# Expert-combine stage of the audio tower: three-copy layout of the combine weights and output bias, and per-unit waits for the final expert accumulation

A Trainium2 kernel in raw Bass, reviewed for correctness before it was run.

## The reference

~~~python
import numpy as np
import jax
import jax.numpy as jnp
def _softmax(x, axis=-1):
    return jax.nn.softmax(x, axis=axis)
def _gelu(x):
    return jax.nn.gelu(x, approximate=True)
def _silu(x):
    return jax.nn.silu(x)
def _sigmoid(x):
    return jax.nn.sigmoid(x)
def _layernorm(x, axis=-1, eps=1e-05):
    m = jnp.mean(x, axis=axis, keepdims=True)
    v = jnp.var(x, axis=axis, keepdims=True)
    return (x - m) / jnp.sqrt(v + eps)
def _scatter_add(tgt, idx, src, axis=0):
    return tgt.at[idx].add(src)
def _segment_sum(src, seg, n):
    return jax.ops.segment_sum(src, seg, n)
kernel_name = 'mk_audio_tower_d1_tok_audfeat512_r4_6a5901'
def setup_inputs(seed: int=0):
    np.random.seed(seed)
    _w = jnp.asarray
    def _rec_inputs():
        import jax
        import jax.numpy as jnp
        _rk = jax.random.key(seed)
        x = 7.22013e-05 + 1.00017 * jax.random.normal(jax.random.fold_in(_rk, 1), (64, 750, 32), jnp.float32)
        return x
    x = _rec_inputs()
    def _L0_tok_setup():
        import jax, jax.numpy as jnp
        import numpy as np
        PATCH_LEN = 16
        PATCH_STRIDE = 8
        D_MODEL = 128
        N_FEATURES = 32
        key = jax.random.key(seed)
        k_x, k_w, k_b = jax.random.split(key, 3)
        x = jax.random.normal(k_x, (64, 1024, N_FEATURES), dtype=jnp.float32)
        in_dim = PATCH_LEN * N_FEATURES
        bound = 1.0 / np.sqrt(in_dim)
        W = jax.random.uniform(k_w, (D_MODEL, in_dim), dtype=jnp.float32, minval=-bound, maxval=bound)
        b = jax.random.uniform(k_b, (D_MODEL,), dtype=jnp.float32, minval=-bound, maxval=bound)
        return {'x': x, 'W': W, 'b': b}
    _L0_tok_all = _L0_tok_setup()
    _L0_tok_in = {k: v for k, v in _L0_tok_all.items() if k in ('W', 'b')}
    del _L0_tok_all
    def _L0_attn_setup():
        import jax, jax.numpy as jnp
        import numpy as np
        DIM = 128
        HEADS = 8
        DIM_HEAD = 64
        INNER = HEADS * DIM_HEAD
        LN_EPS = 1e-05
        key = jax.random.key(seed)
        ks = jax.random.split(key, 6)
        b, n = (2, 512)
        x = jax.random.normal(ks[0], (b, n, DIM), dtype=jnp.float32)
        w_qkv = jax.random.normal(ks[1], (3 * INNER, DIM), dtype=jnp.float32) * DIM ** (-0.5)
        reattn_w = jax.random.normal(ks[2], (HEADS, HEADS), dtype=jnp.float32)
        ln_g = jnp.ones((HEADS,), dtype=jnp.float32)
        ln_b = jnp.zeros((HEADS,), dtype=jnp.float32)
        w_out = jax.random.normal(ks[3], (DIM, INNER), dtype=jnp.float32) * INNER ** (-0.5)
        b_out = jnp.zeros((DIM,), dtype=jnp.float32)
        return {'x': x, 'w_qkv': w_qkv, 'reattn_w': reattn_w, 'ln_g': ln_g, 'ln_b': ln_b, 'w_out': w_out, 'b_out': b_out}
    _L0_attn_all = _L0_attn_setup()
    _L0_attn_in = {k: v for k, v in _L0_attn_all.items() if k in ('w_qkv', 'reattn_w', 'ln_g', 'ln_b', 'w_out', 'b_out')}
    del _L0_attn_all
    def _L0_ffn_setup():
        import jax, jax.numpy as jnp
        import numpy as np
        B, S, H, E, K, DF, SH = (8, 1024, 128, 8, 2, 128, 128)
        key = jax.random.key(seed)
        ks = jax.random.split(key, 10)
        n = lambda i, shape, sc: jax.random.normal(ks[i], shape, jnp.float32) * sc
        return {'hidden_states': n(0, (B, S, H), 1.0), 'gate_w': n(1, (E, H), 0.05), 'w1': n(2, (E, H, DF), 0.05), 'b1': n(3, (E, DF), 0.01), 'w2': n(4, (E, DF, H), 0.05), 'b2': n(5, (E, H), 0.01), 'sw1': n(6, (H, SH), 0.05), 'sb1': n(7, (SH,), 0.01), 'sw2': n(8, (SH, H), 0.05), 'sb2': n(9, (H,), 0.01)}
    _L0_ffn_all = _L0_ffn_setup()
    _L0_ffn_in = {k: v for k, v in _L0_ffn_all.items() if k in ('gate_w', 'w1', 'b1', 'w2', 'b2', 'sw1', 'sb1', 'sw2', 'sb2')}
    del _L0_ffn_all
    return {'x': x, 'L0_tok_W': _L0_tok_in['W'], 'L0_tok_b': _L0_tok_in['b'], 'L0_attn_w_qkv': _L0_attn_in['w_qkv'], 'L0_attn_reattn_w': _L0_attn_in['reattn_w'], 'L0_attn_ln_g': _L0_attn_in['ln_g'], 'L0_attn_ln_b': _L0_attn_in['ln_b'], 'L0_attn_w_out': _L0_attn_in['w_out'], 'L0_attn_b_out': _L0_attn_in['b_out'], 'L0_ffn_gate_w': _L0_ffn_in['gate_w'], 'L0_ffn_w1': _L0_ffn_in['w1'], 'L0_ffn_b1': _L0_ffn_in['b1'], 'L0_ffn_w2': _L0_ffn_in['w2'], 'L0_ffn_b2': _L0_ffn_in['b2'], 'L0_ffn_sw1': _L0_ffn_in['sw1'], 'L0_ffn_sb1': _L0_ffn_in['sb1'], 'L0_ffn_sw2': _L0_ffn_in['sw2'], 'L0_ffn_sb2': _L0_ffn_in['sb2']}
def reference(x, L0_tok_W, L0_tok_b, L0_attn_w_qkv, L0_attn_reattn_w, L0_attn_ln_g, L0_attn_ln_b, L0_attn_w_out, L0_attn_b_out, L0_ffn_gate_w, L0_ffn_w1, L0_ffn_b1, L0_ffn_w2, L0_ffn_b2, L0_ffn_sw1, L0_ffn_sb1, L0_ffn_sw2, L0_ffn_sb2):
    import jax
    import jax.numpy as jnp
    def _L0_tok_ref(x, W, b):
        import jax, jax.numpy as jnp
        import numpy as np
        PATCH_LEN = 16
        PATCH_STRIDE = 8
        D_MODEL = 128
        N_FEATURES = 32
        B, T, C = x.shape
        n_patches = (T - PATCH_LEN) // PATCH_STRIDE + 1
        idx = jnp.arange(n_patches)[:, None] * PATCH_STRIDE + jnp.arange(PATCH_LEN)[None, :]
        patches = x[:, idx, :]
        patches = patches.reshape(B, n_patches, PATCH_LEN * C)
        return jnp.einsum('bpf,df->bpd', patches, W) + b
    def _L0_attn_ref(x, w_qkv, reattn_w, ln_g, ln_b, w_out, b_out):
        import jax, jax.numpy as jnp
        import numpy as np
        DIM = 128
        HEADS = 8
        DIM_HEAD = 64
        INNER = HEADS * DIM_HEAD
        LN_EPS = 1e-05
        b, n, _ = x.shape
        scale = DIM_HEAD ** (-0.5)
        qkv = x @ w_qkv.T
        q, k, v = jnp.split(qkv, 3, axis=-1)
        split_heads = lambda t: t.reshape(b, n, HEADS, DIM_HEAD).transpose(0, 2, 1, 3)
        q, k, v = (split_heads(q), split_heads(k), split_heads(v))
        dots = jnp.einsum('bhid,bhjd->bhij', q, k) * scale
        attn = jax.nn.softmax(dots, axis=-1)
        attn = jnp.einsum('bhij,hg->bgij', attn, reattn_w)
        a = attn.transpose(0, 2, 3, 1)
        mu = jnp.mean(a, axis=-1, keepdims=True)
        var = jnp.mean((a - mu) ** 2, axis=-1, keepdims=True)
        a = (a - mu) * jax.lax.rsqrt(var + LN_EPS) * ln_g + ln_b
        attn = a.transpose(0, 3, 1, 2)
        out = jnp.einsum('bhij,bhjd->bhid', attn, v)
        out = out.transpose(0, 2, 1, 3).reshape(b, n, INNER)
        out = out @ w_out.T + b_out
        return out
    def _L0_ffn_ref(hidden_states, gate_w, w1, b1, w2, b2, sw1, sb1, sw2, sb2):
        import jax, jax.numpy as jnp
        import numpy as np
        B, S, H, E, K, DF, SH = (8, 1024, 128, 8, 2, 128, 128)
        x = hidden_states
        xf = x.reshape(-1, x.shape[-1])
        T = xf.shape[0]
        scores = jax.nn.softmax(xf @ gate_w.T, axis=-1)
        topk_w, topk_i = jax.lax.top_k(scores, K)
        topk_w = topk_w / (topk_w.sum(-1, keepdims=True) + 1e-20)
        combine = jnp.zeros((T, E), xf.dtype).at[jnp.arange(T)[:, None], topk_i].add(topk_w)
        h1 = jax.nn.relu(jnp.einsum('th,ehf->tef', xf, w1) + b1)
        eo = jnp.einsum('tef,efh->teh', h1, w2) + b2
        y = jnp.einsum('te,teh->th', combine, eo)
        shared = jax.nn.relu(xf @ sw1 + sb1) @ sw2 + sb2
        return (y + shared).reshape(x.shape)
    h = _L0_tok_ref(x, L0_tok_W, L0_tok_b)
    h = h + _L0_attn_ref(_layernorm(h, axis=-1), L0_attn_w_qkv, L0_attn_reattn_w, L0_attn_ln_g, L0_attn_ln_b, L0_attn_w_out, L0_attn_b_out)
    h = h + _L0_ffn_ref(_layernorm(h, axis=-1), L0_ffn_gate_w, L0_ffn_w1, L0_ffn_b1, L0_ffn_w2, L0_ffn_b2, L0_ffn_sw1, L0_ffn_sb1, L0_ffn_sw2, L0_ffn_sb2)
    return h
_drawn_inputs = setup_inputs
def setup_inputs(seed=0):
    import zlib
    import numpy as np
    out = dict(_drawn_inputs(seed))
    spreads = {'L0_attn_ln_g': (1.0, 0.2), 'L0_attn_ln_b': (0.0, 0.1), 'L0_attn_b_out': (0.0, 0.8)}
    factors = {'L0_ffn_gate_w': 5.303,
     'L0_ffn_w1': 5.563,
     'L0_ffn_b1': 54.571,
     'L0_ffn_w2': 4.56,
     'L0_ffn_b2': 64.0,
     'L0_ffn_sw1': 4.157,
     'L0_ffn_sb1': 60.003,
     'L0_ffn_sw2': 3.426,
     'L0_ffn_sb2': 64.0}
    for name, (base, spread) in spreads.items():
        noise = np.random.default_rng([zlib.crc32(name.encode()), seed]).standard_normal(out[name].shape)
        drawn = base * np.exp(spread * noise) if base else spread * noise
        out[name] = jnp.asarray(drawn.astype(out[name].dtype))
    for name, factor in factors.items():
        out[name] = (out[name] * factor).astype(out[name].dtype)
    return out
~~~

## The kernel before

This version passed the check below.

Parts that the change does not touch are left out, as marked.

~~~python
from contextlib import ExitStack
import numpy as np
import concourse.bass as bass
from concourse import mybir
F32 = mybir.dt.float32
F32R = mybir.dt.float32r
ALU = mybir.AluOpType
ACT = mybir.ActivationFunctionType
AX_X = mybir.AxisListType.X
B, T, C = 64, 750, 32
PATCH, STRIDE = 16, 8
D = 128
N = (T - PATCH) // STRIDE + 1
HEADS, DH = 8, 64
E = 8
SLOTS = 4
NG = B // SLOTS
W = SLOTS * N
NS = 96
PAIRS = STRIDE * C
NP2 = N + 1
KT = PATCH * C // D
IC = 16
CHUNKS = 6
STARTS = [0, 15, 30, 46, 61, 76]
HALF = CHUNKS // 2
LN_EPS = 1e-5
N_ROUTE = 18
BEHIND = {"dots": 0, "max": 0, "exa": 0, "exb": 0, "inv": 0, "mix": 1, "sq": 1, "rstd": 1, "scale": 1,
          "av": 2, "ev": 2}
STEPS = [
    ("dots", 0), "Z0", ("max", 0), "Z1", "Z2", "Z3", "Z4", "C0", ("mix", 0), ("exa", 0), ("sq", 0), "C1", "C2",
    ("exb", 0), ("inv", 0), ("av", 0), ("ev", 0), "Z5", "C3", "C4", ("dots", 1), "C5", "H0", ("rstd", 0),
    ("scale", 0), "Z6", ("max", 1), "Z7", "H2", "Z8", "C6", "C7", "H1", "H4", "H3", ("av", 1), "V2", "XE",
    ("ev", 1), "XO", ("exa", 1), ("mix", 1), ("exb", 1), "YF", ("sq", 1), "OP", "shift", ("rstd", 1), ("scale", 1),
    ("inv", 1), "TK", "TH2", ("dots", 2), ("max", 2), ("exa", 2), "TH", "NH2", ("mix", 2), ("exb", 2), ("av", 2),
    ("ev", 2), "NH", ("sq", 2), "V3", "TX2", ("dots", 3), ("max", 3), "TX", ("rstd", 2), ("inv", 2), "RT", "V0",
    "Y0", ("scale", 2), "Y1", "XS", "Y2", ("exa", 3), "Y3", "R2", "Y4", "OT", ("mix", 3), "Y5", "R3", ("sq", 3),
    "Y6", "BS", ("exb", 3), ("av", 3), ("rstd", 3), "Y7", "V1", ("inv", 3), "CT", ("ev", 3), ("scale", 3),
]
LAG = {"XE": 1, "XO": 1, "TK": 1, "TH": 1, "NH": 1, "TX": 1, "BS": 1, "V0": 1, "V1": 1, "V2": 0, "V3": 0,
       "OP": -1, "TH2": -1, "NH2": -1, "TX2": -1, "RT": -1, "R2": -1, "R3": -1, "CT": -1, "YF": -2, "OT": -2,
       "shift": 0}
LAG.update({f"Y{h}": 1 for h in range(HEADS)})
LAG.update({f"Z{e}": -2 for e in range(E + 1)})
LAG.update({f"C{e}": -2 for e in range(E)})
LAG.update({f"H{k}": -2 for k in range(E // 2 + 1)})
LAG["XS"] = 1
NO_FILL = ("shift", "NH", "NH2", "R2", "R3", "XS", "H0", "H1", "H2", "H3", "H4")
FILLS = [step for step in STEPS if isinstance(step, str) and step not in NO_FILL]
UNITS_BY_POOL = ("H0", "H2", "H4")
UNITS = ("H0", "H1", "H2", "H3", "H4")
NBANK = 3
BANK = {step: n % NBANK for n, step in enumerate(FILLS)}
BANK.update({"pT": 2, "pB": 0, "pA0": 2, "pA1": 1, "pV": 2, "pO": 1, "pM": 2})
LAYOUT = ("pT", "pB", "pA0", "pA1", "prepW", "pV", "prepX", "pO", "pM", "prepE")
SETUP_START = ["XE", "XO", "pT", "pB", "TK", "pA0", "TH", "pA1", "prepW", "NH", "pV", "TX", "pO", "prepX"]
SPLIT_STEPS = ["pT", "pA0", "pA1", "pV", "pO"]
FIRST, STEADY, END = -1, 2, NG - 2
LAST = NG + 2
def exists(n, count):
    return not isinstance(n, int) or 0 <= n < count
def present(step, G):
    if isinstance(step, tuple):
        kind, s = step
        return exists(SLOTS * G + s - BEHIND[kind], B)
# ... lines 67 to 75 left out
ORDERS_END = [[
# ... lines 77 to 90 left out
]]
def order(G):
    if isinstance(G, int) and G == 0:
        return ORDER_0
# ... lines 95 to 97 left out
SETUP = SETUP_START + [step for step in STEPS if present(step, FIRST) and step not in SETUP_START]
SETUP[SETUP.index("Y5"):SETUP.index("Y5")] = ["pM"]
SETUP += ["prepE"]
TAIL = [(step, G) for G in range(END, LAST) for step in order(G) if present(step, G)]
# ... lines 102 to 116 left out
def audio_tower(nc, x, tok_W, tok_b, w_qkv, reattn_w, ln_g, ln_b, w_out, b_out, gate_w, w1, b1, w2, b2,
                sw1, sb1, sw2, sb2, ident_dram, rev_dram, out):
    with ExitStack() as ctx:
        def sb(name, shape, dt=F32):
            return ctx.enter_context(nc.sbuf_tensor(name, shape, dt))
        def split(name, shape):
            return sb(name + "_hi", shape, F32R), sb(name + "_lo", shape, F32R)
        def sem(name):
            return ctx.enter_context(nc.semaphore(name))
        ps_dots = ctx.enter_context(nc.psum_tensor("ps_dots", [128, 2, 512], F32))
        ps_mix = ctx.enter_context(nc.psum_tensor("ps_mix", [128, 2, 512], F32))
        ps_av = ctx.enter_context(nc.psum_tensor("ps_av", [128, 512], F32))
        ps_fill = [ctx.enter_context(nc.psum_tensor(f"ps_fill{k}", [128, 512], F32)) for k in range(NBANK)]
        ident = sb("ident", [128, 128])
        rev = sb("rev", [N, SLOTS, E])
        eps = sb("eps", [128, SLOTS])
        ones = sb("ones", [128, SLOTS])
        scratch = sb("scratch", [N, 1])
        minus_half = sb("minus_half", [128, SLOTS])
        qkv = sb("qkv", [128, 12, 128])
        vecs = sb("vecs", [12, 128])
        gate_nat = sb("gate_nat", [E, 128])
        b2_sb = sb("b2_sb", [E, 128])
        lng = sb("lng", [128, HEADS])
        lnb = sb("lnb", [128, HEADS])
        mixw = sb("mixw", [128, HEADS])
        mixmean = sb("mixmean", [128, 2])
        mixc = sb("mixc", [128, HEADS])
        diag16 = sb("diag16", [128, IC])
        mixk = sb("mixk", [128, HEADS, IC])
        tokT = split("tokT", [128, KT, 128])
        woT_split = split("woT_split", [128, 4, 128])
        wvT = split("wvT", [128, 4, 128])
        A = split("A", [128, HEADS, 128])
        M = sb("M", [128, 128])
        vecT = sb("vecT", [128, 32])
        w2_split = split("w2_split", [128, E + 1, 128])
        w1_split = split("w1_split", [128, E + 1, 128])
        gateT = split("gateT", [128, E])
        pick = sb("pick", [64, E, 128], F32R)
        b2_both = sb("b2_both", [64, 128], F32R)
        b2_low = sb("b2_low", [E, 128], F32R)
        xin = sb("xin", [NS, SLOTS, PAIRS])
        xe = split("xe", [128, SLOTS, NP2])
        xo = split("xo", [128, SLOTS, NP2])
        hT = sb("hT", [128, SLOTS, N])
        hT_old = sb("hT_old", [128, SLOTS, N])
        stats = [sb(f"stats{k}", [N, SLOTS, 6]) for k in range(2)]
        mv = [sb(f"mv{k}", [N, SLOTS, 2]) for k in range(2)]
        vare = [sb(f"vare{k}", [N, SLOTS]) for k in range(2)]
        rstd = [sb(f"rstd{k}", [N, SLOTS]) for k in range(2)]
        xn = [sb(f"xn{k}", [NS, SLOTS, 128]) for k in range(2)]
        xT = sb("xT", [128, W + NS - N])
        xT_split = split("xT_split", [128, W])
# ... lines 171 to 190 left out
        logit = sb("logit", [N, SLOTS, E])
        shift_l = sb("shift_l", [N, SLOTS, E])
        exl = sb("exl", [N, SLOTS, E])
        key1 = sb("key1", [N, SLOTS, E])
        hot1 = sb("hot1", [N, SLOTS, E])
        rest = sb("rest", [N, SLOTS, E])
        key2 = sb("key2", [N, SLOTS, E])
        hot2 = sb("hot2", [N, SLOTS, E])
        top = sb("top", [N, 8, SLOTS])
        combine = sb("combine", [NS, SLOTS, E])
        combT = sb("combT", [64, W], F32R)
        act1 = sb("act1", [128, E + 1, W])
        act1_split = split("act1_split", [128, E + 1, W])
        def blocks(buffer, first, count):
            flat = buffer.rearrange("p e w -> p (e w)")
            return flat[:, 128 * first:128 * (first + count)].rearrange("p (k m) -> p k m", m=128)
        ex_rows, probs_rows = [m[:, :, :, :].rearrange("p a c n -> p a (c n)") for m in (ex, probs)]
        w1_sb = blocks(act1[:, :, :], 0, E + 1)
        w2_sb = blocks(act1[:, :, :], E + 1, E + 1)
        tok_nat = blocks(ex_rows, 0, KT)
        wo_nat = blocks(ex_rows, KT, 4)
# ... lines 212 to 249 left out
        stats_ready = [sem(f"stats_ready{k}") for k in range(2)]
        mv_ready = [sem(f"mv_ready{k}") for k in range(2)]
        vare_ready = [sem(f"vare_ready{k}") for k in range(2)]
        rstd_ready = [sem(f"rstd_ready{k}") for k in range(2)]
        xsum_ready = sem("xsum_ready")
        high_ready = [sem(f"high_ready{k}") for k in range(3)]
        patch_high = sem("patch_high")
        xT_ready = sem("xT_ready")
        units_high = sem("units_high")
        units_ready = sem("units_ready")
        shifted = sem("shifted")
        exl_ready = sem("exl_ready")
        route = sem("route")
        def products(out, stationary, moving, start=True, stop=True):
            (s_hi, s_lo), (m_hi, m_lo) = stationary, moving
            nc.tensor.matmul(out, s_hi, m_hi, start=start, stop=False)
            nc.tensor.matmul(out, s_hi, m_lo, start=False, stop=False)
            return nc.tensor.matmul(out, s_lo, m_hi, start=False, stop=stop)
        def at_least(eng, s, value):
            if isinstance(value, int) and value <= 0:
                return
            eng.wait_ge(s, value)
        def wait_filled(eng, step, G=0):
            at_least(eng, filled[BANK[step]], fills_before(step, G, 1))
        def wait_emptied(eng, step, G=0):
            if step in LAYOUT or present(step, G):
                at_least(eng, emptied[BANK[step]], fills_before(step, G, 1))
        def wait_free(eng, step, G=0):
            at_least(eng, emptied[BANK[step]], fills_before(step, G))
        def wait_read(eng, G, earlier, step=None):
            def position(other, back):
                if isinstance(G, int):
# ... lines 282 to 288 left out
            for _, back, other in last.values():
                if other == step:
                    wait_free(eng, step, G)
                else:
                    wait_emptied(eng, other, G - back)
        def chunked(ps):
            whole = ps[:, 0:W]
# ... lines 296 to 303 left out
        def weight_parts(step):
            (hi, lo), pick_heads, scale = {
                "pT": (tokT, slice(0, 4), 1.0), "pV": (wvT, slice(0, 4), 1.0), "pO": (woT_split, slice(0, 4), 1.0),
                "pA0": (A, slice(0, HEADS, 2), DH ** -0.5), "pA1": (A, slice(1, HEADS, 2), DH ** -0.5)}[step]
            return hi[:, pick_heads, :], lo[:, pick_heads, :], scale
        def low_units(eng, step, G):
            k = int(step[1])
            two = slice(2 * k, min(2 * k + 2, E + 1))
            before = [other for other in order(G) if other in UNITS].index(step)
            eng.wait_ge(units_high, len(UNITS) * (G + LAG[step]) + before + 1)
            hi, lo = [m[:, two, :] for m in act1_split]
            eng.tensor_tensor(lo, act1[:, two, :], hi.bitcast(F32), ALU.subtract).then_inc(units_ready, 1)
        def bank(step):
            return ps_fill[BANK[step]]
        def run(eng, do, prepare=None):
            def iteration(G):
                for step in order(G):
                    if present(step, G):
                        do(step, G)
            for step in SETUP:
                if step not in LAYOUT:
                    do(step, FIRST)
                elif prepare:
                    prepare(step)
            for G in range(FIRST + 1, STEADY):
                iteration(G)
            with eng.Fori(STEADY, END) as G:
                iteration(G)
            for step, G in TAIL:
                do(step, G)
        x_rows = x.rearrange("b t c -> b (t c)")
        x_pairs = x_rows[:, 0:NP2 * PAIRS].rearrange("b (p k) -> p b k", p=NP2)
        out_rows = out.rearrange("b p d -> p b d")
        N_FIRST, N_CONSTS = 7, 13
        block = ctx.enter_context(nc.Block())
        @block.sync
        def _(sp):
            def load(g):
                sp.dma_start(xin[0:NP2, :, :], x_pairs[:, bass.ds(SLOTS * g, SLOTS), :]).then_inc(x_loaded, 16)
            first = [
                (tok_nat[:, :, :], tok_W.rearrange("d (k f) -> d k f", k=KT)),
                (vecs[0:8, :], b1), (vecs[8:9, :], sb1.unsqueeze(0)), (vecs[9:10, :], sb2.unsqueeze(0)),
                (vecs[10:11, :], tok_b.unsqueeze(0)), (vecs[11:12, :], b_out.unsqueeze(0)),
                (gate_nat[:, :], gate_w),
            ]
            consts = [
                (lng[:, :], bass.AP(tensor=ln_g.tensor, offset=0, ap=[[0, 128], [1, HEADS]])),
                (wo_nat[:, :, :], w_out.rearrange("d (k f) -> d k f", k=4)),
                (lnb[:, :], bass.AP(tensor=ln_b.tensor, offset=0, ap=[[0, 128], [1, HEADS]])),
                (b2_sb[:, :], b2), (rev[:, :, :], rev_dram),
            ]
            for h in range(HEADS):
                consts.append((mixw[IC * h:IC * h + IC, :],
                               bass.AP(tensor=reattn_w.tensor, offset=HEADS * h, ap=[[0, IC], [1, HEADS]])))
            assert len(first) == N_FIRST and len(consts) == N_CONSTS
            sp.dma_start(ident[:, :], ident_dram).then_inc(ident_loaded, 16)
            sp.wait_ge(xin_cleared, 1)
            load(0)
            for dst, src in first:
                sp.dma_start(dst, src).then_inc(first_loaded, 16)
            sp.dma_start(qkv[:, :, :], w_qkv.rearrange("(c p) d -> p c d", p=128)).then_inc(qkv_loaded, 16)
            for dst, src in consts:
                sp.dma_start(dst, src).then_inc(consts_loaded, 16)
            sp.dma_start(w1_sb[:, 0:E, :], w1.rearrange("e h f -> h e f")).then_inc(experts_loaded, 16)
# ... lines 368 to 381 left out
        def _(pe):
# ... lines 383 to 389 left out
            def prepare(step):
                if step.startswith("prep"):
                    return
                if step == "pT":
                    pe.wait_ge(first_loaded, 16 * N_FIRST)
                if step == "pA0":
                    pe.wait_ge(qkv_loaded, 16)
                if step == "pV":
                    pe.wait_ge(wv_g_ready, 1)
                if step == "pO":
                    pe.wait_ge(consts_loaded, 16 * N_CONSTS)
                if step == "pM":
                    wait_emptied(pe, "pO")
# ... lines 403 to 452 left out
            def do(step, G):
# ... lines 454 to 468 left out
                if step == "XE":
                    if isinstance(G, int) and G == FIRST:
                        pe.wait_ge(pool_consts, 1)
                        pe.wait_ge(ident_loaded, 16)
                    pe.wait_ge(x_loaded, 16 * g + 16)
                if step == "BS":
                    pe.wait_ge(xsum_ready, g + 1)
                if step == "OP":
                    pe.wait_ge(oT_ready, SLOTS * g + SLOTS)
                if step == "CT":
                    pe.wait_ge(route, N_ROUTE * (g + 1))
                if step == "YF":
                    pe.wait_ge(units_ready, (E // 2 + 1) * (g + 1))
                if step == "RT" and isinstance(G, int):
                    pe.wait_ge(experts_loaded, 64)
                    pe.wait_ge(experts_ready, 3)
                operands = {
                    "TK": [("XE", 0), ("XO", 0)],
                    "TH": [("TK", 0)],
                    "TH2": [("OP", 0)],
                    "TX": [("TH", 0)],
                    "TX2": [("TH2", 0)],
# ... lines 491 to 504 left out
                elif step == "TK":
                    for k in range(KT):
                        rows = [m[:, :, k // 2:k // 2 + N] for m in (xe, xo)[k % 2]]
                        last = products(ps[:, 0:W], [w[:, k, :] for w in tokT], rows, k == 0, k == KT - 1)
                    last.then_inc(done, 1)
                elif step in ("TH", "TH2"):
                    src = hT if step == "TH" else h2T
# ... lines 512 to 517 left out
                elif step[0] == "Y" and step != "YF":
                    products(ps[:, 0:W], [a[:, int(step[1]), :] for a in A], [m[:, 0:W] for m in xT_split])\
                        .then_inc(done, 1)
                elif step[0] == "V":
                    o = N * int(step[1])
                    products(ps[0:N, :], [m[:, o:o + N] for m in xT_split], [w[:, :, :] for w in wvT])\
                        .then_inc(done, 1)
                elif step == "BS":
                    pe.matmul(ps[:, 0:SLOTS], M[:, :], xsum[:, :], start=True, stop=True).then_inc(done, 1)
                elif step == "OP":
                    for k in range(4):
                        last = products(ps[:, 0:W], [w[:, k, :] for w in woT_split], [m[:, k, :, :] for m in oT],
                                        k == 0, k == 3)
                    last.then_inc(done, 1)
                elif step == "RT":
                    for s in range(SLOTS):
                        last = products(ps[0:N, E * s:E * s + E], [m[:, N * s:N * s + N] for m in x2T],
                                        [w[:, :] for w in gateT])
                    last.then_inc(done, 1)
                elif step == "CT":
                    transposes(step, G, [(ps[0:E, N * s:N * s + NS], combine[:, s, :], ident[0:NS, 0:NS])
                                         for s in range(SLOTS)])
                elif step[0] == "Z":
                    products(ps[:, 0:W], [w[:, int(step[1]), :] for w in w1_split], [m[:, :] for m in x2T])\
                        .then_inc(done, 1)
                elif step[0] == "C":
                    pe.matmul(ps[:, 0:W], pick[:, int(step[1]), :], combT[:, :], start=True, stop=True)\
                      .then_inc(done, 1)
                elif step == "YF":
                    pe.matmul(ps[:, 0:W], b2_both[:, :], combT[:, :], start=True, stop=False)
                    pe.matmul(ps[:, 0:W], b2_low[:, :], combT[0:E, :], start=False, stop=False)
                    for e in range(E + 1):
                        last = products(ps[:, 0:W], [w[:, e, :] for w in w2_split],
                                        [m[:, e, :] for m in act1_split], False, e == E)
                    last.then_inc(done, 1)
                elif step == "OT":
                    transposes(step, G, [(ps[0:N, 128 * s:128 * s + 128], fT[:, s, :], ident[:, :])
                                         for s in range(SLOTS)])
            run(pe, do, prepare)
        @block.scalar
        def _(act):
            def empty(step, G, dst, src, **kw):
                wait_filled(act, step, G)
                act.activation(dst, src, kw.pop("func", ACT.Copy), **kw).then_inc(emptied[BANK[step]], 1)
            def softmax_exp(b, s, half):
                if half == 0:
# ... lines 564 to 585 left out
            def prepare(step):
                if step in SPLIT_STEPS:
                    hi, _, scale = weight_parts(step)
                    wait_filled(act, step)
                    act.activation(hi, by4(bank(step)[:, :]), ACT.Copy, scale=scale).then_inc(weight_high, 1)
                if step == "pB":
                    wait_emptied(act, "pB")
            def do(step, G):
                if isinstance(step, tuple):
# ... lines 595 to 598 left out
                    if kind == "ev":
                        act.wait_ge(av_ready, b + 1)
                        act.activation(oT[0][:, :, (s - 2) % SLOTS, :], values(), ACT.Copy).then_inc(oT_high, 1)
                    if kind == "sq":
                        square(b)
# ... lines 604 to 610 left out
                if step[0] == "H":
# ... lines 612 to 614 left out
                    two = slice(2 * k, min(2 * k + 2, E + 1))
                    act.activation(act1_split[0][:, two, :], act1[:, two, :], ACT.Copy).then_inc(units_high, 1)
                if step in NO_FILL:
                    return
# ... lines 619 to 626 left out
                          bias=vecT[:, 10:11])
                elif step == "TX":
                    wait_filled(act, step, G)
                    act.activation(xT_split[0][:, :], ps[:, 0:W], ACT.Copy).then_inc(high_ready[0], 1)
                elif step == "TX2":
                    wait_filled(act, step, G)
                    act.activation(x2T[0][:, :], ps[:, 0:W], ACT.Copy).then_inc(high_ready[1], 1)
                elif step == "CT":
                    wait_filled(act, step, G)
                    act.activation(combT[0:E, :], ps[0:E, 0:W], ACT.Copy).then_inc(high_ready[2], 1)
                elif step in ("Y0", "Y2", "Y4", "Y6"):
                    empty(step, G, yT[:, :, :, int(step[1]), :], chunked(ps))
                elif step in ("V0", "V2", "V3"):
                    empty(step, G, v_sb[:, int(step[1]), :], ps[0:N, :])
                elif step[0] == "Z":
                    e = int(step[1])
                    if e == 0:
                        at_least(act, units_ready, (E // 2 + 1) * g)
                        if present("YF", G - 1):
                            wait_filled(act, "YF", G - 1)
                    wait_filled(act, step, G)
                    ins = act.activation(act1[:, e, :], ps[:, 0:W], ACT.Relu, bias=vecT[:, e:e + 1])
                    ins.then_inc(emptied[BANK[step]], 1)
                elif step == "OT":
                    at_least(act, stored, 16 * g)
                    empty(step, G, ostage[:, :, :].rearrange("p s n -> p (s n)"), ps[0:N, :])
            run(act, do, prepare)
        @block.vector
        def _(dve):
# ... lines 656 to 659 left out
            steps = [0]
            def halves(hi, lo, value):
                dve.tensor_copy(hi, value).then_inc(halved, 1)
                steps[0] += 1
                dve.wait_ge(halved, steps[0])
                return dve.tensor_tensor(lo, value, hi.bitcast(F32), ALU.subtract)
            def prepare(step):
                if step == "prepW":
                    dve.wait_ge(qkv_loaded, 16)
                    dve.wait_ge(consts_loaded, 16 * N_CONSTS)
                    for half in range(2):
                        rows = slice(DH * half, DH * half + DH)
# ... lines 672 to 675 left out
                if step == "pO":
                    dve.wait_ge(weight_high, SPLIT_STEPS.index(step) + 1)
                    for half in range(2):
                        rows = slice(DH * half, DH * half + DH)
                        dve.tensor_tensor(woTb[rows, :, :], by4(bank(step)[rows, :]),
                                          lnb[rows, half::2].unsqueeze(2).broadcast_to([DH, 4, 128]), ALU.mult)
                if step in SPLIT_STEPS:
                    hi, lo, scale = weight_parts(step)
                    dve.wait_ge(weight_high, SPLIT_STEPS.index(step) + 1)
                    dve.scalar_tensor_tensor(out=lo, in0=by4(bank(step)[:, :]), scalar=scale, in1=hi.bitcast(F32),
                                             op0=ALU.mult, op1=ALU.subtract).then_inc(emptied[BANK[step]], 1)
                if step == "pB":
                    wait_filled(dve, "pB")
                    dve.tensor_copy(vecT[:, 0:12], bank("pB")[:, 0:12])
                    halves(gateT[0][:, :], gateT[1][:, :], bank("pB")[:, 16:24]).then_inc(emptied[BANK["pB"]], 1)
                if step == "pM":
                    wait_filled(dve, "pM")
                    dve.tensor_copy(M[:, :], bank("pM")[:, 0:128]).then_inc(emptied[BANK["pM"]], 1)
                if step == "prepX":
                    dve.tensor_reduce(mixmean[:, 0:1], mixw[:, :], AX_X, ALU.add).then_inc(prep, 1)
                    dve.tensor_reduce(diag16[:, :], ident[:, :].rearrange("p (h i) -> p i h", i=IC), AX_X, ALU.add)\
                       .then_inc(prep, 1)
                    dve.wait_ge(prep, 2)
                    dve.tensor_scalar(mixmean[:, 1:2], mixmean[:, 0:1], 1.0 / HEADS, None, ALU.mult).then_inc(prep, 1)
                    dve.wait_ge(prep, 3)
                    dve.tensor_scalar(mixc[:, :], mixw[:, :], mixmean[:, 1:2], None, ALU.subtract).then_inc(prep, 1)
                    dve.wait_ge(prep, 4)
                    dve.tensor_tensor(mixk[:, :, :], diag16[:, :].unsqueeze(1).broadcast_to([128, HEADS, IC]),
                                      mixc[:, :].unsqueeze(2).broadcast_to([128, HEADS, IC]), ALU.mult)\
                       .then_inc(mixk_ready, 1)
                if step == "prepE":
                    halves(b2_both[0:E, :], b2_low[:, :], b2_sb[:, :]).then_inc(halved, 1)
                    steps[0] += 1
                    dve.tensor_copy(b2_both[32:32 + E, :], b2_sb[:, :])
                    dve.tensor_tensor(pick[:, :, :], ident[0:64, 0:E].unsqueeze(2).broadcast_to([64, E, 128]),
                                      ident[0:64, 32:32 + E].unsqueeze(2).broadcast_to([64, E, 128]), ALU.add)\
                       .then_inc(experts_ready, 1)
            def norm_stats(k, step, G):
                g = G + LAG[step]
                ps = bank(step)
                wait_filled(dve, step, G)
                for s in range(SLOTS):
                    last = dve.bn_stats(stats[k][:, s, :], ps[0:N, 128 * s:128 * s + 128])
                last.then_inc(stats_ready[k], 1)
                dve.wait_ge(stats_ready[k], g + 1)
# ... lines 721 to 732 left out
            def routing(step, G):
                g = G + LAG[step]
                steps = [{"RT": 0, "R2": 2, "R3": 12}[step]]
                def link(ins):
                    steps[0] += 1
                    ins.then_inc(route, 1)
                    dve.wait_ge(route, N_ROUTE * g + steps[0])
                def wide(a):
                    return a.unsqueeze(2).broadcast_to([N, SLOTS, E])
                if step == "RT":
# ... lines 743 to 746 left out
                elif step == "R2":
# ... lines 748 to 756 left out
                    link(dve.tensor_reduce(top[:, 3, :], key2[:, :, :], AX_X, ALU.max))
                    link(dve.tensor_tensor(hot2[:, :, :], key2[:, :, :], wide(top[:, 3, :]), ALU.is_equal))
                    link(dve.tensor_tensor(hot1[:, :, :], hot1[:, :, :], hot2[:, :, :], ALU.add))
                else:
                    dve.wait_ge(exl_ready, g + 1)
                    link(dve.tensor_reduce(top[:, 4, :], exl[:, :, :], AX_X, ALU.add))
                    link(dve.tensor_tensor(key1[:, :, :], exl[:, :, :], hot1[:, :, :], ALU.mult))
                    link(dve.tensor_reduce(top[:, 5, :], key1[:, :, :], AX_X, ALU.add))
                    link(dve.scalar_tensor_tensor(out=top[:, 6, :], in0=top[:, 4, :], scalar=1e-20, in1=top[:, 5, :],
                                                  op0=ALU.mult, op1=ALU.add))
                    link(dve.reciprocal(top[:, 7, :], top[:, 6, :]))
                    link(dve.tensor_tensor(combine[0:N, :, :], key1[:, :, :], wide(top[:, 7, :]), ALU.mult))
                assert steps[0] == {"RT": 2, "R2": 12, "R3": N_ROUTE}[step]
            def scores_max(b):
                dve.wait_ge(dots_ready, b + 1)
                at_least(dve, exp_ready, b)
                scores = ps_dots[:, :, 0:HALF * NS].rearrange("p a (c j) -> p a c j", c=HALF)
                dve.tensor_reduce(negmax[:, :].rearrange("p (a c) -> p a c", a=2),
                                  scores[:, :, :, 0:N], AX_X, ALU.max, negate=True).then_inc(max_ready, 1)
            def invert_sums(b, s):
                dve.wait_ge(exp_ready, b + 1)
                at_least(dve, probs_ready, b - 1)
                dve.reciprocal(rinv[:, s % 2, :], sums[:, s % 2, :]).then_inc(rinv_ready, 1)
            def scale_mixed(b, s):
# ... lines 781 to 795 left out
            def do(step, G):
                if isinstance(step, tuple):
# ... lines 798 to 805 left out
                    if kind == "ev":
                        dve.wait_ge(oT_high, b + 1)
                        hi, lo = [m[:, :, (s - 2) % SLOTS, :] for m in oT]
                        dve.tensor_tensor(lo, values(), hi.bitcast(F32), ALU.subtract).then_inc(oT_ready, 1)
                    return
                if step in ("RT", "R2", "R3"):
# ... lines 812 to 836 left out
                elif step == "OP":
                    wait_emptied(dve, "YF", G)
                    at_least(dve, shifted, G)
                    wait_filled(dve, step, G)
# ... lines 841 to 845 left out
                elif step in ("TX", "TX2"):
                    hi, lo = xT_split if step == "TX" else x2T
                    dve.wait_ge(high_ready[int(step == "TX2")], g + 1)
                    dve.tensor_tensor(lo[:, :], ps[:, 0:W], hi[:, :].bitcast(F32), ALU.subtract)\
                       .then_inc(emptied[BANK[step]], 1)
                elif step == "BS":
                    at_least(dve, shifted, G + 1)
                    if isinstance(G, int) and G == FIRST:
                        wait_emptied(dve, "pB")
                    wait_filled(dve, step, G)
                    dve.tensor_scalar(bias[:, :], ps[:, 0:SLOTS], vecT[:, 11:12], None, ALU.add)\
                       .then_inc(emptied[BANK[step]], 1)
                elif step == "CT":
                    dve.wait_ge(high_ready[2], g + 1)
                    dve.tensor_tensor(combT[32:32 + E, :], ps[0:E, 0:W], combT[0:E, :].bitcast(F32), ALU.subtract)\
                       .then_inc(emptied[BANK[step]], 1)
                elif step[0] == "C":
                    e = int(step[1])
                    wait_filled(dve, step, G)
                    wait_emptied(dve, f"Z{e}", G)
                    ins = dve.tensor_tensor(act1[:, e, :], ps[:, 0:W], act1[:, e, :], ALU.mult)
                    ins.then_inc(emptied[BANK[step]], 1)
                elif step == "YF":
                    wait_filled(dve, step, G)
                    dve.scalar_tensor_tensor(out=fT[:, :, :].rearrange("p s n -> p (s n)"), in0=ps[:, 0:W],
                                             scalar=vecT[:, 9:10], in1=h2T[:, :, :].rearrange("p s n -> p (s n)"),
                                             op0=ALU.add, op1=ALU.add).then_inc(emptied[BANK[step]], 1)
            run(dve, do, prepare)
        @block.gpsimd
        def _(pool):
            pool.memset(xin[:, :, :], 0.0).then_inc(xin_cleared, 1)
            pool.memset(minus_half[:, :], -0.5)
            for tile in xn:
                pool.memset(tile[:, :, :], 0.0)
            pool.memset(combine[:, :, :], 0.0)
            pool.memset(combT[:, :].bitcast(F32), 0.0)
            pool.memset(b2_both[:, :].bitcast(F32), 0.0)
            pool.memset(xT[:, W:], 0.0)
            pool.memset(aT[:, :, HEADS * N:], 0.0)
            pool.memset(ones[:, :], 1.0)
            pool.memset(eps[:, :], LN_EPS).then_inc(pool_consts, 1)
            pool.wait_ge(pool_consts, 1)
            def prepare(step):
                if step == "prepE":
                    pool.wait_ge(experts_loaded, 64)
                    for n, ((hi, lo), raw) in enumerate([(w1_split, w1_sb), (w2_split, w2_sb)]):
                        pool.tensor_scalar(hi[:, :, :], raw, 1.0, 0.0, ALU.mult, ALU.add).then_inc(experts_high, 1)
                        pool.wait_ge(experts_high, n + 1)
                        pool.tensor_tensor(lo[:, :, :], raw, hi[:, :, :].bitcast(F32), ALU.subtract)\
                            .then_inc(experts_ready, 1)
            def do(step, G):
                if isinstance(step, tuple):
                    kind, s = step
                    b = SLOTS * G + s - BEHIND[kind]
                    if kind == "inv":
                        pool.wait_ge(rinv_ready, b + 1)
                        at_least(pool, mix_ready, b - 1)
                        pool.tensor_tensor(probs[:, s % 2, :, :], ex[:, s % 2, :, :],
                                           rinv[:, s % 2, :].unsqueeze(2).broadcast_to([128, CHUNKS, N]),
                                           ALU.mult).then_inc(probs_ready, 1)
                    if kind == "sq":
                        pool.wait_ge(sq_ready, b + 1)
# ... lines 908 to 917 left out
                if step == "XS":
# ... lines 919 to 921 left out
                    hi, lo = [m[:, :].bitcast(F32) for m in xT_split]
                    pool.tensor_tensor(xT[:, 0:W], hi, lo, ALU.add).then_inc(xT_ready, 1)
                if step in UNITS_BY_POOL:
                    low_units(pool, step, G)
# ... lines 926 to 939 left out
_INS = ['x', 'L0_tok_W', 'L0_tok_b', 'L0_attn_w_qkv', 'L0_attn_reattn_w', 'L0_attn_ln_g', 'L0_attn_ln_b',
        'L0_attn_w_out', 'L0_attn_b_out', 'L0_ffn_gate_w', 'L0_ffn_w1', 'L0_ffn_b1', 'L0_ffn_w2', 'L0_ffn_b2',
        'L0_ffn_sw1', 'L0_ffn_sb1', 'L0_ffn_sw2', 'L0_ffn_sb2']
def kernel(**inputs):
# ... lines 944 to 947 left out
    for name in _INS:
        a = np.ascontiguousarray(inputs[name])
        arrays[f"in_{name}"] = a
        args.append(nc.dram_tensor(f"in_{name}", a.shape, mybir.dt.from_np(a.dtype), kind="ExternalInput").ap())
    consts = {"ident": np.eye(128, dtype=np.float32),
              "rev": np.broadcast_to(np.arange(E, 0, -1, dtype=np.float32), (N, SLOTS, E)).copy()}
    for name, a in consts.items():
        arrays[f"const_{name}"] = a
        args.append(nc.dram_tensor(f"const_{name}", a.shape, F32, kind="ExternalInput").ap())
    args.append(nc.dram_tensor("out_0", (B, N, D), F32, kind="ExternalOutput").ap())
# ... lines 958 to 961 left out
~~~

## The change

The combine weights are written three times, at column offsets 0, 32 and 64 of a wider `combine`, so that one transpose puts high, low and high copies at aligned partitions of `combT`. `b2_all` holds b2's high part twice and its low part once, which lets a single 128-row matmul form all three bias products. The shared `units_ready` semaphore becomes `pool_units` and `dve_units`. The `YF` accumulation can then start with the bias and take each pair of experts as soon as its low half is ready.

~~~diff
--- before.py
+++ after.py
@@ -25,8 +25,11 @@
 STARTS = [0, 15, 30, 46, 61, 76]
 HALF = CHUNKS // 2
 LN_EPS = 1e-5
 N_ROUTE = 18
+COPY = 32
+COPIES = 3
+ROWS_CT = (COPIES - 1) * COPY + E
 BEHIND = {"dots": 0, "max": 0, "exa": 0, "exb": 0, "inv": 0, "mix": 1, "sq": 1, "rstd": 1, "scale": 1,
           "av": 2, "ev": 2}
 STEPS = [
     ("dots", 0), "Z0", ("max", 0), "Z1", "Z2", "Z3", "Z4", "C0", ("mix", 0), ("exa", 0), ("sq", 0), "C1", "C2",
@@ -49,8 +52,9 @@
 NO_FILL = ("shift", "NH", "NH2", "R2", "R3", "XS", "H0", "H1", "H2", "H3", "H4")
 FILLS = [step for step in STEPS if isinstance(step, str) and step not in NO_FILL]
 UNITS_BY_POOL = ("H0", "H2", "H4")
 UNITS = ("H0", "H1", "H2", "H3", "H4")
+UNITS_BY_DVE = tuple(unit for unit in UNITS if unit not in UNITS_BY_POOL)
 NBANK = 3
 BANK = {step: n % NBANK for n, step in enumerate(FILLS)}
 BANK.update({"pT": 2, "pB": 0, "pA0": 2, "pA1": 1, "pV": 2, "pO": 1, "pM": 2})
 LAYOUT = ("pT", "pB", "pA0", "pA1", "prepW", "pV", "prepX", "pO", "pM", "prepE")
@@ -135,9 +139,9 @@
         minus_half = sb("minus_half", [128, SLOTS])
         qkv = sb("qkv", [128, 12, 128])
         vecs = sb("vecs", [12, 128])
         gate_nat = sb("gate_nat", [E, 128])
-        b2_sb = sb("b2_sb", [E, 128])
+        b2_sb = sb("b2_sb", [2 * COPY + E, 128])
         lng = sb("lng", [128, HEADS])
         lnb = sb("lnb", [128, HEADS])
         mixw = sb("mixw", [128, HEADS])
         mixmean = sb("mixmean", [128, 2])
@@ -152,11 +156,10 @@
         vecT = sb("vecT", [128, 32])
         w2_split = split("w2_split", [128, E + 1, 128])
         w1_split = split("w1_split", [128, E + 1, 128])
         gateT = split("gateT", [128, E])
-        pick = sb("pick", [64, E, 128], F32R)
-        b2_both = sb("b2_both", [64, 128], F32R)
-        b2_low = sb("b2_low", [E, 128], F32R)
+        pick = sb("pick", [128, E, 128], F32R)
+        b2_all = sb("b2_all", [128, 128], F32R)
         xin = sb("xin", [NS, SLOTS, PAIRS])
         xe = split("xe", [128, SLOTS, NP2])
         xo = split("xo", [128, SLOTS, NP2])
         hT = sb("hT", [128, SLOTS, N])
@@ -196,10 +199,10 @@
         rest = sb("rest", [N, SLOTS, E])
         key2 = sb("key2", [N, SLOTS, E])
         hot2 = sb("hot2", [N, SLOTS, E])
         top = sb("top", [N, 8, SLOTS])
-        combine = sb("combine", [NS, SLOTS, E])
-        combT = sb("combT", [64, W], F32R)
+        combine = sb("combine", [NS, SLOTS, 128])
+        combT = sb("combT", [128, W], F32R)
         act1 = sb("act1", [128, E + 1, W])
         act1_split = split("act1_split", [128, E + 1, W])
         def blocks(buffer, first, count):
             flat = buffer.rearrange("p e w -> p (e w)")
@@ -255,9 +258,10 @@
         high_ready = [sem(f"high_ready{k}") for k in range(3)]
         patch_high = sem("patch_high")
         xT_ready = sem("xT_ready")
         units_high = sem("units_high")
-        units_ready = sem("units_ready")
+        pool_units = sem("pool_units")
+        dve_units = sem("dve_units")
         shifted = sem("shifted")
         exl_ready = sem("exl_ready")
         route = sem("route")
         def products(out, stationary, moving, start=True, stop=True):
@@ -311,9 +315,10 @@
             two = slice(2 * k, min(2 * k + 2, E + 1))
             before = [other for other in order(G) if other in UNITS].index(step)
             eng.wait_ge(units_high, len(UNITS) * (G + LAG[step]) + before + 1)
             hi, lo = [m[:, two, :] for m in act1_split]
-            eng.tensor_tensor(lo, act1[:, two, :], hi.bitcast(F32), ALU.subtract).then_inc(units_ready, 1)
+            done = pool_units if step in UNITS_BY_POOL else dve_units
+            eng.tensor_tensor(lo, act1[:, two, :], hi.bitcast(F32), ALU.subtract).then_inc(done, 1)
         def bank(step):
             return ps_fill[BANK[step]]
         def run(eng, do, prepare=None):
             def iteration(G):
@@ -333,9 +338,9 @@
                 do(step, G)
         x_rows = x.rearrange("b t c -> b (t c)")
         x_pairs = x_rows[:, 0:NP2 * PAIRS].rearrange("b (p k) -> p b k", p=NP2)
         out_rows = out.rearrange("b p d -> p b d")
-        N_FIRST, N_CONSTS = 7, 13
+        N_FIRST, N_CONSTS = 7, 12 + COPIES
         block = ctx.enter_context(nc.Block())
         @block.sync
         def _(sp):
             def load(g):
@@ -349,10 +354,12 @@
             consts = [
                 (lng[:, :], bass.AP(tensor=ln_g.tensor, offset=0, ap=[[0, 128], [1, HEADS]])),
                 (wo_nat[:, :, :], w_out.rearrange("d (k f) -> d k f", k=4)),
                 (lnb[:, :], bass.AP(tensor=ln_b.tensor, offset=0, ap=[[0, 128], [1, HEADS]])),
-                (b2_sb[:, :], b2), (rev[:, :, :], rev_dram),
+                (rev[:, :, :], rev_dram),
             ]
+            for r in range(COPIES):
+                consts.append((b2_sb[COPY * r:COPY * r + E, :], b2))
             for h in range(HEADS):
                 consts.append((mixw[IC * h:IC * h + IC, :],
                                bass.AP(tensor=reattn_w.tensor, offset=HEADS * h, ap=[[0, IC], [1, HEADS]])))
             assert len(first) == N_FIRST and len(consts) == N_CONSTS
@@ -476,10 +483,8 @@
                 if step == "OP":
                     pe.wait_ge(oT_ready, SLOTS * g + SLOTS)
                 if step == "CT":
                     pe.wait_ge(route, N_ROUTE * (g + 1))
-                if step == "YF":
-                    pe.wait_ge(units_ready, (E // 2 + 1) * (g + 1))
                 if step == "RT" and isinstance(G, int):
                     pe.wait_ge(experts_loaded, 64)
                     pe.wait_ge(experts_ready, 3)
                 operands = {
@@ -534,22 +539,31 @@
                         last = products(ps[0:N, E * s:E * s + E], [m[:, N * s:N * s + N] for m in x2T],
                                         [w[:, :] for w in gateT])
                     last.then_inc(done, 1)
                 elif step == "CT":
-                    transposes(step, G, [(ps[0:E, N * s:N * s + NS], combine[:, s, :], ident[0:NS, 0:NS])
+                    transposes(step, G, [(ps[:, N * s:N * s + NS], combine[:, s, :], ident[0:NS, 0:NS])
                                          for s in range(SLOTS)])
                 elif step[0] == "Z":
                     products(ps[:, 0:W], [w[:, int(step[1]), :] for w in w1_split], [m[:, :] for m in x2T])\
                         .then_inc(done, 1)
                 elif step[0] == "C":
                     pe.matmul(ps[:, 0:W], pick[:, int(step[1]), :], combT[:, :], start=True, stop=True)\
                       .then_inc(done, 1)
                 elif step == "YF":
-                    pe.matmul(ps[:, 0:W], b2_both[:, :], combT[:, :], start=True, stop=False)
-                    pe.matmul(ps[:, 0:W], b2_low[:, :], combT[0:E, :], start=False, stop=False)
-                    for e in range(E + 1):
-                        last = products(ps[:, 0:W], [w[:, e, :] for w in w2_split],
-                                        [m[:, e, :] for m in act1_split], False, e == E)
+                    pe.matmul(ps[:, 0:W], b2_all[:, :], combT[:, :], start=True, stop=False)
+                    units = [unit for unit in order(G) if unit in UNITS]
+                    for unit in units:
+                        if unit in UNITS_BY_POOL:
+                            ahead = [u for u in units if u in UNITS_BY_POOL].index(unit)
+                            pe.wait_ge(pool_units, len(UNITS_BY_POOL) * g + ahead + 1)
+                        else:
+                            ahead = [u for u in units if u in UNITS_BY_DVE].index(unit)
+                            pe.wait_ge(dve_units, len(UNITS_BY_DVE) * g + ahead + 1)
+                        k = int(unit[1])
+                        for e in range(2 * k, min(2 * k + 2, E + 1)):
+                            last = products(ps[:, 0:W], [w[:, e, :] for w in w2_split],
+                                            [m[:, e, :] for m in act1_split], False,
+                                            unit == units[-1] and e == min(2 * k + 1, E))
                     last.then_inc(done, 1)
                 elif step == "OT":
                     transposes(step, G, [(ps[0:N, 128 * s:128 * s + 128], fT[:, s, :], ident[:, :])
                                          for s in range(SLOTS)])
@@ -632,17 +646,18 @@
                     wait_filled(act, step, G)
                     act.activation(x2T[0][:, :], ps[:, 0:W], ACT.Copy).then_inc(high_ready[1], 1)
                 elif step == "CT":
                     wait_filled(act, step, G)
-                    act.activation(combT[0:E, :], ps[0:E, 0:W], ACT.Copy).then_inc(high_ready[2], 1)
+                    act.activation(combT[0:ROWS_CT, :], ps[0:ROWS_CT, 0:W], ACT.Copy).then_inc(high_ready[2], 1)
                 elif step in ("Y0", "Y2", "Y4", "Y6"):
                     empty(step, G, yT[:, :, :, int(step[1]), :], chunked(ps))
                 elif step in ("V0", "V2", "V3"):
                     empty(step, G, v_sb[:, int(step[1]), :], ps[0:N, :])
                 elif step[0] == "Z":
                     e = int(step[1])
                     if e == 0:
-                        at_least(act, units_ready, (E // 2 + 1) * g)
+                        at_least(act, pool_units, len(UNITS_BY_POOL) * g)
+                        at_least(act, dve_units, len(UNITS_BY_DVE) * g)
                         if present("YF", G - 1):
                             wait_filled(act, "YF", G - 1)
                     wait_filled(act, step, G)
                     ins = act.activation(act1[:, e, :], ps[:, 0:W], ACT.Relu, bias=vecT[:, e:e + 1])
@@ -703,13 +718,18 @@
                     dve.tensor_tensor(mixk[:, :, :], diag16[:, :].unsqueeze(1).broadcast_to([128, HEADS, IC]),
                                       mixc[:, :].unsqueeze(2).broadcast_to([128, HEADS, IC]), ALU.mult)\
                        .then_inc(mixk_ready, 1)
                 if step == "prepE":
-                    halves(b2_both[0:E, :], b2_low[:, :], b2_sb[:, :]).then_inc(halved, 1)
+                    low = slice((COPIES - 1) * COPY, (COPIES - 1) * COPY + E)
+                    for r in range(COPIES):
+                        rows = slice(COPY * r, COPY * r + E)
+                        last = dve.tensor_copy(b2_all[rows, :], b2_sb[rows, :])
+                    last.then_inc(halved, 1)
                     steps[0] += 1
-                    dve.tensor_copy(b2_both[32:32 + E, :], b2_sb[:, :])
-                    dve.tensor_tensor(pick[:, :, :], ident[0:64, 0:E].unsqueeze(2).broadcast_to([64, E, 128]),
-                                      ident[0:64, 32:32 + E].unsqueeze(2).broadcast_to([64, E, 128]), ALU.add)\
+                    dve.wait_ge(halved, steps[0])
+                    dve.tensor_tensor(b2_all[low, :], b2_sb[low, :], b2_all[low, :].bitcast(F32), ALU.subtract)
+                    dve.tensor_tensor(pick[:, :, :], ident[:, 0:E].unsqueeze(2).broadcast_to([128, E, 128]),
+                                      ident[:, COPY:COPY + E].unsqueeze(2).broadcast_to([128, E, 128]), ALU.add)\
                        .then_inc(experts_ready, 1)
             def norm_stats(k, step, G):
                 g = G + LAG[step]
                 ps = bank(step)
@@ -764,9 +784,12 @@
                     link(dve.tensor_reduce(top[:, 5, :], key1[:, :, :], AX_X, ALU.add))
                     link(dve.scalar_tensor_tensor(out=top[:, 6, :], in0=top[:, 4, :], scalar=1e-20, in1=top[:, 5, :],
                                                   op0=ALU.mult, op1=ALU.add))
                     link(dve.reciprocal(top[:, 7, :], top[:, 6, :]))
-                    link(dve.tensor_tensor(combine[0:N, :, :], key1[:, :, :], wide(top[:, 7, :]), ALU.mult))
+                    spread = combine[0:N, :, 0:COPIES * COPY].rearrange("p s (r e) -> p s r e", r=COPIES)[:, :, :, 0:E]
+                    link(dve.tensor_tensor(
+                        spread, key1[:, :, :].unsqueeze(2).broadcast_to([N, SLOTS, COPIES, E]),
+                        top[:, 7, :].unsqueeze(2).unsqueeze(3).broadcast_to([N, SLOTS, COPIES, E]), ALU.mult))
                 assert steps[0] == {"RT": 2, "R2": 12, "R3": N_ROUTE}[step]
             def scores_max(b):
                 dve.wait_ge(dots_ready, b + 1)
                 at_least(dve, exp_ready, b)
@@ -856,9 +879,10 @@
                     dve.tensor_scalar(bias[:, :], ps[:, 0:SLOTS], vecT[:, 11:12], None, ALU.add)\
                        .then_inc(emptied[BANK[step]], 1)
                 elif step == "CT":
                     dve.wait_ge(high_ready[2], g + 1)
-                    dve.tensor_tensor(combT[32:32 + E, :], ps[0:E, 0:W], combT[0:E, :].bitcast(F32), ALU.subtract)\
+                    low = combT[COPY:COPY + E, :]
+                    dve.tensor_tensor(low, ps[COPY:COPY + E, 0:W], low.bitcast(F32), ALU.subtract)\
                        .then_inc(emptied[BANK[step]], 1)
                 elif step[0] == "C":
                     e = int(step[1])
                     wait_filled(dve, step, G)
@@ -878,9 +902,9 @@
             for tile in xn:
                 pool.memset(tile[:, :, :], 0.0)
             pool.memset(combine[:, :, :], 0.0)
             pool.memset(combT[:, :].bitcast(F32), 0.0)
-            pool.memset(b2_both[:, :].bitcast(F32), 0.0)
+            pool.memset(b2_all[:, :].bitcast(F32), 0.0)
             pool.memset(xT[:, W:], 0.0)
             pool.memset(aT[:, :, HEADS * N:], 0.0)
             pool.memset(ones[:, :], 1.0)
             pool.memset(eps[:, :], LN_EPS).then_inc(pool_consts, 1)
~~~

## The check

The check is the build for the chip, then a run in the instruction-level simulator with its race detector on. The run must end, and the outputs must be finite and agree with the reference within bounds. The ways it can end:

A. it passes
B. a data race: two accesses to the same memory (SBUF, PSUM or DRAM) that nothing orders, a PSUM bank conflict among them
C. a semaphore race: a wait that different increments can meet, or an increment or clear that is not ordered with a wait and can change what the wait sees
D. deadlock or hang: instructions wait on each other for ever, whether the build finds the cycle, the simulator stops, or the run times out
E. NaN or inf turns up in an output or on the way
F. wrong values: finite, but they differ from the reference by more than the check allows
G. a read of memory that was never written or still holds another tile's data, or an access out of bounds
H. the build refuses the kernel: no space, an operand or instruction that the hardware rules do not allow, or a check of the builder such as low-precision accumulation
I. the chip stops the program with an error

## The review, before the run

**Unit semaphores.** This is the riskiest area.
- `low_units` now increments `pool_units` for H0, H2, H4 and `dve_units` for H1, H3. Each semaphore therefore has one in-order producer.
- In the steady order the units run H0, H2, H1, H4, H3. For group g, PE waits for pool 3g+1, pool 3g+2, dve 2g+1, pool 3g+3 and dve 2g+2, in that order.
- Each wait names the increment of exactly the unit read next. PE, Pool and DVE all take the unit order from the same `order(G)`, so special orders at the ends stay consistent.
- H and `YF` share lag -2, so every group contributes exactly 3 and 2 increments over the unrolled trips, the `Fori` and the tail.
- The high half is covered transitively, because Pool and DVE wait on `units_high` before they increment.

**Reuse of `act1` and `act1_split`.** ACT's `Z0` waits for `pool_units` at 3g and `dve_units` at 2g, which is every unit of the earlier groups. It then waits for the previous `YF` fill. That covers the readers of both buffers.

**Deadlock.** The waits sit at the same place in PE's program as the old one or later, after the bias matmul. PE issues all `C` and `Z` work before `YF`, as it did, so no new cycle appears.

**Accumulation flags.** `b2_all` starts the group with `start=True`, and every product uses `start=False`. Only the last unit at `e == min(2 * k + 1, E)` stops it. For H4 that is e=8, for H3 e=7.

**`combT`.**
- ACT now writes rows 0–71, including rows 32–39, which DVE overwrites in place.
- DVE waits on `high_ready[2]` first, and PE's consumers wait for DVE's `emptied`.
- The next ACT write waits for the next `CT` fill. PE issues that after the earlier `C` and `YF` reads, so the new ACT/DVE write-after-write is ordered through PE.

**PSUM for `CT`.** The output grows from 8 to 128 partitions of the same bank. `wait_free` counts whole-bank releases, so the wider footprint meets no unfinished reader. Columns end at 276+96=372, below 512. ACT reads first and DVE second, which avoids the same-bank collision described on the Trainium skill's PSUM page.

**Algebra.** `combT` holds high, low, high at 0, 32, 64. `b2_all` holds high, high, low. The product is the same three terms as before. `pick` is one at rows e and 32+e and zero at 64–71, so the third copy is not counted twice.

**Uninitialised data.** `combine`, `combT` and `b2_all` are cleared over their full new sizes before `pool_consts`. Of `b2_sb`, only the three loaded row ranges are read. The unused rows of the 128-row contraction are zero in both operands.

**`prepE`.** The third copy, rows 64–71, carries the `halved` increment. DVE waits for it before subtracting in place on those rows. One increment matches one step. `experts_ready` follows on the same in-order engine and still totals 3.

**DMA count.** Four constants, three b2 copies and eight `mixw` loads give 15 = `12 + COPIES`.

**Operand rules.** Partition starts are 0, 32 and 64. The two SBUF inputs of the b2 subtraction share a quadrant, as the Trainium skill's VectorE page asks. `spread` needs three free dimensions ([128,4],[32,3],[1,8]), and both inputs broadcast to that shape. Three-dimensional patterns are what `tensor_tensor` takes.

**Routing count.** R3 still makes six links, from 12 to 18.

**Space.** `combine` grows by 1920 bytes per partition and the bias tiles shrink by 512, so the net is about 1.4 KiB. Staging weights inside `act1` and `ex` suggests that space is limited. A rough sum of about 185 KiB, with some buffers not shown, is below the 208 KiB on the SBUF page.

**Numerics.** Only the summation order of the experts and of the three bias products changes, after routing is decided.

The least trusted place is the per-unit wait arithmetic in `YF` under the orders that are not shown. `low_units` already relies on the same lists holding all five units.

A 88%, B 3%, C 1%, D 2%, E 1%, F 1%, G 1%, H 3%, I 0%

Forecast: A

## The result

The version passed the check. It also gave the right result on a Trainium2 chip.

## Why

No version with a part left out was run. The passing check shows that the whole holds; the reasons below come from the code, and each slip named is not run.

**Unit waits in `YF`.** `done = pool_units if step in UNITS_BY_POOL else dve_units` gives each semaphore one engine as its only producer.
- In the order of `STEPS` the units run H0, H2, H1, H4, H3. For group g, PE waits for pool 3g+1, pool 3g+2, dve 2g+1, pool 3g+3 and dve 2g+2, each just before the products of that unit.
- Each engine works its own units in order, so a count names one unit. Over the 16 groups the totals are 48 and 32.
- Had the single `units_ready` been kept with thresholds 5g+n, Pool could have finished H0, H2 and H4 before DVE finished H1. The third increment would then have let PE read the low half of experts 2 and 3 too early.

**Reuse of `act1` and `act1_split`.** ACT's `Z0` waits for 3g and 2g, and then for the fill of the previous `YF`. PE finishes that fill only after all five unit waits, so the fill alone seems to cover both counts. The two count waits read as a second guard.

**No cycle.** H0 to H4 stand before `YF` in `STEPS`, and PE issues the `Z` and `C` fills they depend on earlier still. The new waits stand where the old single wait stood, or later.

**`combT`.** ACT writes rows 0–71, and DVE then replaces rows 32–39 after `dve.wait_ge(high_ready[2], g + 1)`.
- ACT's next write waits for the next `CT` fill. In the order of `STEPS`, PE issues that fill after the `C` and `YF` steps that read the old contents.
- Without the DVE wait, the new overlap between the two writers would have been an unordered pair.

**Zero rows.** The contraction of the bias matmul in `YF` and of the `C` matmuls now runs over 128 rows.
- Rows 72–127 of `combT` stay zero from its memset.
- Rows 8–31 and 40–63 are rewritten for every group from the transpose. They stay zero because `spread` writes only `[:, :, :, 0:E]` of each 32-column block, and `pool.memset(combine[:, :, :], 0.0)` clears the rest over the new shape.
- With those columns left unwritten, they would have held the NaN with which the simulator fills unwritten memory, and the zero weights would not have made that safe.

**Algebra.** `combT` holds high, low, high against `b2_all` holding high, high, low, which are the three old terms. `pick` adds `ident[:, 0:E]` and `ident[:, COPY:COPY + E]` only. A third block there would have given twice the high part plus the low part.

**Setup counts.** The constants are 4+3+8 = 15, equal to `12 + COPIES`. The copy of rows 64–71 is the one that increments `halved`, and `dve.wait_ge(halved, steps[0])` stands before the in-place subtraction on those rows.

The evidence does not settle the unit order in the special orders at the ends, whose lines are left out. PE and the producers index the same `order(G)`, and the passing run covers those trips. Whether the change gains time is not shown.

## On a chip

The simulator pass left open whether the real timing of Pool, DVE, ACT and PE and the chip's own float32r arithmetic would give the same result; the reported run on a Trainium2 chip gave the right result. One correct run samples the timing and does not prove every interleaving, so the ordering argument rests on the waits in the code.

## The review in hindsight

The forecast was right. The deciding step was "Each wait names the increment of exactly the unit read next", reached by writing out the five thresholds after noting that each semaphore has one in-order producer. The `combT` argument, that the next `CT` fill follows the earlier `C` and `YF` reads on PE, closed the other new hazard.

One step was thinner than it looked. "The unused rows of the 128-row contraction are zero in both operands" is true, but the review credits it to the initial clears in general. Rows 8–31 and 40–63 of `combT` are overwritten for every group, so their zeros depend on the untouched columns of `combine` and on `spread` taking only `0:E` of each block. The review had both lines at hand and did not join them.

## What to carry to other kernels

When one wait for a whole batch is split into waits per part, give each producing compute engine its own semaphore and write out the threshold for every part in the order in which that engine makes them. Parts that DMAs produce, when they are in flight together and waited for one by one, need a semaphore for each part, because DMAs issued by one engine need not complete in order. When a contraction is widened with padding rows, follow the padding to its last writer on every trip, since an initial clear is not enough if a later copy rewrites those rows. When copies of an operand are stacked, check every other reader of the stack, so that none counts a copy twice.
